# A change to a kernel

A Trainium2 kernel in raw Bass. Each change is traced through the code before it is run; then its result is given, and at the end why.

## The inputs

From the reference program:

~~~python
kernel_name = 'mk_early_fusion_embed_d4_tok_img768_r4_b00562'
~~~

The reference program's inputs, by name, type and shape:

~~~text
x: float32 [16, 3, 84, 84]
x_txt: int32 [16, 77]
L0_tok_conv_w: float32 [192, 3, 16, 16]
L0_tok_conv_b: float32 [192]
L0_tok_pos_table: float32 [1024, 192]
L0_txt_token_embeddings: float32 [50257, 192]
L0_attn_position_embeds: float32 [511, 192]
L0_attn_Wq: float32 [4, 48, 192]
L0_attn_Wk: float32 [4, 48, 192]
L0_attn_bk: float32 [768]
L0_attn_Wv: float32 [4, 48, 48]
L0_attn_bv: float32 [192]
L0_attn_r_kernel: float32 [192, 12, 64]
L0_attn_r_w_bias: float32 [12, 64]
L0_attn_r_r_bias: float32 [12, 64]
L0_attn_Wo: float32 [192, 192]
L0_attn_bo: float32 [192]
L0_attn_gamma: float32 [192]
L0_attn_beta: float32 [192]
L0_ffn_slots: float32 [64, 192]
L0_ffn_scale: float32 [64]
L0_ffn_fc1_weight: float32 [64, 192, 768]
L0_ffn_fc1_bias: float32 [64, 768]
L0_ffn_fc2_weight: float32 [64, 768, 192]
L0_ffn_fc2_bias: float32 [64, 192]
L0_ffn_norm_weight: float32 [192]
L1_attn_ln1_g: float32 [192]
L1_attn_ln1_b: float32 [192]
L1_attn_in_proj_w: float32 [192, 768]
L1_attn_conv_w: float32 [384, 4]
L1_attn_conv_b: float32 [384]
L1_attn_out_proj_w: float32 [384, 192]
L1_attn_ln2_g: float32 [192]
L1_attn_ln2_b: float32 [192]
L1_attn_qkv_w: float32 [192, 576]
L1_attn_qkv_b: float32 [576]
L1_attn_attn_proj_w: float32 [192, 192]
L1_attn_attn_proj_b: float32 [192]
L1_attn_ln3_g: float32 [192]
L1_attn_ln3_b: float32 [192]
L1_attn_ffn1_w: float32 [192, 768]
L1_attn_ffn1_b: float32 [768]
L1_attn_ffn2_w: float32 [768, 192]
L1_attn_ffn2_b: float32 [192]
L1_ffn_router_w: float32 [8, 192]
L1_ffn_w1: float32 [8, 512, 192]
L1_ffn_w2: float32 [8, 192, 512]
L2_attn_w_q: float32 [192, 768]
L2_attn_w_k: float32 [192, 768]
L2_attn_w_v: float32 [192, 768]
L2_attn_w_o: float32 [768, 192]
L2_attn_b_o: float32 [192]
L2_ffn_in_weight: float32 [768, 192]
L2_ffn_in_bias: float32 [768]
L2_ffn_out_weight: float32 [768, 192]
L3_attn_W_qkv: float32 [192, 576]
L3_attn_b_qkv: float32 [576]
L3_ffn_router_w: float32 [8, 192]
L3_ffn_w1: float32 [8, 192, 768]
L3_ffn_b1: float32 [8, 768]
L3_ffn_w2: float32 [8, 768, 192]
L3_ffn_b2: float32 [8, 192]
~~~

## The kernel

This version passes the check below. Parts that the changes do not touch are left out, as marked.

~~~python
from contextlib import ExitStack, contextmanager
import numpy as np
import concourse.bass as bass
from concourse import mybir
F32 = mybir.dt.float32
I32 = mybir.dt.int32
ACT = mybir.ActivationFunctionType
ALU = mybir.AluOpType
AX = mybir.AxisListType
NB = 16
T = 102
NPATCH = 25
D = 192
KD = 96
GB = 4
NG = NB // GB
TG = GB * T
HEADS = 12
HPU = 3
UPB = HEADS // HPU
TU = HPU * T
FF = 768
FT = FF // 128
NSLOT = 64
NE = 8
# ... lines 26 to 30 left out
QUADS = 16
NREL = 2 * T - 1
# ... lines 33 to 51 stand in the diff
class Count:
    def __init__(self, who, notes):
# ... lines 54 to 58 left out
    def now(self, name):
        n = self.total.get(name, 0) + self.turn.get(name, 0)
        per = self.per.get(name, 0)
        return n + self.i * per if self.i is not None and per else n
# ... lines 63 to 65 left out
    def take(self, name, by=1):
        self.one(name, by)
        return self.now(name)
    def bank(self, banks):
        n = self.turns_of_banks.get(banks, 0)
        self.turns_of_banks[banks] = n + 1
        return banks[n % len(banks)]
# ... lines 73 to 90 left out
def build(nc, t, out, scratch, flat, notes):
    rows_in = nc.dram_tensor("rows_in", (T * NB, 2 * TILE), F32, kind="Internal").ap()
    rows_out = nc.dram_tensor("rows_out", (2 * T * NB + TILES * TILE, D), F32, kind="Internal").ap()
    ctx = ExitStack()
    with ctx:
        def sb(name, shape, dt=F32):
            return ctx.enter_context(nc.sbuf_tensor(name, shape, dt))
        sem = {}
# ... lines 99 to 102 left out
        KT, HT = KZ[:, 0, :, :], KZ[:, 1, :, :]
        KALL = KZ[:].rearrange("p a k t -> p (a k) t")
        V = sb("V", [T, GB * HEADS * 64])
        WM = sb("WM", [128, 10752])
        SLOTS = sb("SLOTS", [128, 5760])
        AREA = sb("AREA", [128, 13620])
        H = sb("H", [T, NB, D])
# ... lines 110 to 112 left out
        QT = sb("QT", [128, 6, TG])
# ... lines 114 to 162 left out
        flat_kt = KT.rearrange("p k t -> p (k t)")
        flat_ht = HT.rearrange("p k t -> p (k t)")
        XG, XTG = ([flat_kt[:, 2 * TILE * j:2 * TILE * (j + 1)] for j in js]
# ... lines 166 to 175 stand in the diff
            return WM[:, 0:NE * n * D].rearrange("p (e w) -> p e w", e=NE)
        def first_weights(r, n):
            c = r * (FF + FF // 2)
# ... lines 179 to 181 left out
        ident = sb("ident", [128, 128])
        ones = sb("ones", [128, 128])
        marked = sb("marked", [1, 8])
        amarked = sb("amarked", [1, 8])
# ... lines 186 to 196 left out
        LG = sb("LG", [T, NB, NE])
        E1 = [QT[0:T, j, 0:NB * NE].rearrange("p (b e) -> p b e", b=NB) for j in range(6)]
# ... lines 199 to 216 stand in the diff
            at = [0]
            def piece(parts, *shape):
                n = int(np.prod(shape))
                ap = AREA[0:parts, at[0]:at[0] + n]
# ... lines 221 to 240 left out
        posE = ON[0][0:NPATCH, 2 * D:4 * D].rearrange("p (a d) -> p a d", a=2)
        slS = sb("slS", [NSLOT, 1])
# ... lines 243 to 250 stand in the diff
        win1, wout1 = a1(KD, 2, 2 * INNER), a1(128, CT3, D)
        cw1, cb1 = a1(128, CT3, KCONV), a1(128, CT3)
# ... lines 253 to 259 left out
        a2 = area()
        a2(KD, 2, NB * T)
        wq2, wk2, wv2 = a2(KD, 2, FF), a2(KD, 2, FF), a2(KD, 2, FF)
        wo2, bo2 = a2(128, 6, D), a2(T, D)
# ... lines 264 to 270 stand in the diff
        for r in range(WRING):
            signal(f"expert_in{r}", f"expert_used{r}")
        for r in range(XRING):
            signal(f"gathered{r}")
        for r in range(YRING):
            signal(f"scattered{r}")
        signal("patches_loaded", "ids_loaded", "words_loaded", "words_behind", "w0_loaded", "w1_loaded", "w2_loaded",
# ... lines 278 to 288 left out
               "exp_ready",
               "pr_ready", "pr_stored", "pos_loaded0", "pos_loaded1", "pos_used",
# ... lines 291 to 299 stand in the diff
        def head(buf, h, per_tile, dk, cols):
            unit, j = h // HPU, h % HPU
            p = (unit % per_tile) * (128 // per_tile)
            return buf[p:p + dk, (unit // per_tile) * HPU + j, cols]
        def cols(bb):
            return slice(bb * T, (bb + 1) * T)
# ... lines 306 to 308 left out
        SCORES, VALUES = (SBANKS + XBANKS[:1], SBANKS), (OBANKS[:1] + XBANKS[1:], OBANKS[:1])
# ... lines 310 to 325 left out
        def _(sp):
            at = Count("sp", notes)
            def load(dst, src, name):
                sp.dma_start(dst, src).then_inc(sem[name], at.one(name, 16))
# ... lines 330 to 352 left out
            with at.loop(sp, NG) as g:
                for bb in range(GB):
# ... lines 355 to 359 left out
                    sp.wait_ge(sem["pr_stored"], at.now("pr_stored"))
                    if bb < 2:
                        sp.wait_ge(sem["pos_used"], at.now("pos_used"))
# ... lines 363 to 365 left out
                    for r0, r1 in ROW_PARTS:
                        shifted = bass.AP(tensor=flat.tensor,
                                          offset=(g * GB + bb) * (T * row) + (T - 1) + r0 * (row - 1),
# ... lines 369 to 397 left out
            sp.dma_start(second_weights(I1 // 128), t["m1w2"].rearrange("e p f d -> p e (f d)")
                         ).then_inc(sem["second_loaded"], 16)
            def store_rows(layer):
                for g in range(NG):
                    sp.wait_ge(sem["rows_ready"], at.take("rows_ready"))
                    for c0, c1, to in ((0, D, 0), (TILE, D, D)):
                        for p0, p1 in ROW_PARTS:
                            there = rows_in.rearrange("(t b) d -> t b d", b=NB)[p0:p1, g * GB:(g + 1) * GB, to:to + c1 - c0]
                            sp.dma_start(there, XS[layer][p0:p1, g * GB:(g + 1) * GB, c0:c1]
                                         ).then_inc(sem["rows_stored"], 16)
                sp.wait_ge(sem["rows_stored"], at.take("rows_stored", STORED))
            def load_experts(w1, n):
                sp.wait_ge(sem["experts_known"], at.take("experts_known"))
# ... lines 411 to 421 left out
                for r in range(WRING):
                    if r != (TILES - 1) % WRING:
                        at.one(f"expert_used{r}")
# ... lines 425 to 445 stand in the diff
            with at.loop(sp, NG) as g:
                sp.wait_ge(sem["out_ready"], at.take("out_ready"))
                for p0, p1 in ROW_PARTS:
                    sp.dma_start(out[p0:p1, bass.ds(g * GB, GB), :], H[p0:p1, bass.ds(g * GB, GB), :]
# ... lines 450 to 452 left out
        def _(pool):
            at = Count("pool", notes)
            def step(ins):
                ins.then_inc(sem["pool_step"], at.one("pool_step"))
                pool.wait_ge(sem["pool_step"], at.now("pool_step"))
# ... lines 458 to 461 left out
            step(pool.affine_select(out=ident[:], in_=ident[:], compare_op=ALU.not_equal, fill=1.0, base=0,
                                    pattern=[[-1, 128]], channel_multiplier=1))
# ... lines 464 to 497 left out
            pool.wait_ge(sem["power_out"], at.now("power_out"))
            for half in range(2):
                pool.memset(KZ[64 - 64 * half:128 - 64 * half, half, :, :], 0.0
                            ).then_inc(sem["halves_cleared"], at.one("halves_cleared"))
            pool.wait_ge(sem["halves_cleared"], at.now("halves_cleared"))
# ... lines 503 to 505 left out
            pool.iota(NAMES[:], pattern=[[NB * T, 2], [1, NB]], base=1, channel_multiplier=NB,
                      allow_small_or_imprecise_dtypes=True)
            pool.iota(SPILL[:], pattern=[[TILE, TILES]], base=2 * NB * T + 1, channel_multiplier=1,
                      allow_small_or_imprecise_dtypes=True)
# ... lines 510 to 516 left out
            for buf, n in ((YTF, NSLOT), (YTH, NSLOT // 2)):
                pool.memset(buf[:, n * NB:(n + 1) * NB], 0.0).then_inc(sem["yt_padded"], 1)
# ... lines 519 to 521 left out
            pool.tensor_copy(PICK.rearrange("p (s c) -> p s c", s=NSLOT), ident[0:NSLOT, 0:NSLOT].unsqueeze(2).to_broadcast([NSLOT, NSLOT, 32])
                             ).then_inc(sem["yt_padded"], 1)
            pool.wait_ge(sem["fc1_used1"], fills_of(1))
# ... lines 525 to 535 stand in the diff
            pool.wait_ge(sem["area_cleared"], 1)
            step(pool.memset(wqk1, 0.0))
            pool.wait_ge(sem["w1_loaded"], 16 * W1_LOADS)
            for k in range(2):
                for q in range(2):
                    dst = wqk1[:, k, q * 384:(q + 1) * 384].rearrange("p (j u d) -> p u j d", j=HPU, d=32)
                    src = wqkv1[:, k, q * D:(q + 1) * D].rearrange("p (u j d) -> p u j d", j=HPU, d=16)
                    last = pool.tensor_copy(dst[:, :, :, 0:16], src)
            last.then_inc(sem["padded"], 1)
# ... lines 545 to 558 left out
            pool.wait_ge(sem["gated"], at.now("gated") + CT3)
            pool.wait_ge(sem["power_out"], at.now("power_out"))
            pool.memset(KZ[:], 0.0).then_inc(sem["halves_cleared"], at.one("halves_cleared"))
            pool.wait_ge(sem["halves_cleared"], at.now("halves_cleared"))
            def attention_inputs():
                with at.loop(pool, NG - 1):
                    powers(1)
                    probabilities()
# ... lines 567 to 575 stand in the diff
                                            bounds_check=NB * T - 1, oob_is_err=False
                                            ).then_inc(sem[f"gathered{i % XRING}"], 16)
                pool.wait_ge(sem["rows_stored"], loads * STORED)
                pool.wait_ge(sem["tokens_known"], at.take("tokens_known"))
                for i in range(XRING):
                    gather(i)
                pool.wait_ge(sem["targets_known"], at.take("targets_known"))
                for i in range(TILES):
                    pool.wait_ge(sem["y_ready"], at.take("y_ready"))
                    pool.indirect_dma_start(rows_out, bass.IndirectOffsetOnAxis(ap=TARGET[:, i:i + 1], axis=0),
                                            YO[i % YRING], None,
                                            bounds_check=2 * NB * T + TILES * TILE - 1, oob_is_err=False
                                            ).then_inc(sem[f"scattered{i % YRING}"], 16)
# ... lines 589 to 594 left out
            for r in range(YRING):
                pool.wait_ge(sem[f"scattered{r}"], 16 * len(range(r, TILES, YRING)))
            for half in range(2):
                pool.memset(KZ[64 - 64 * half:128 - 64 * half, half, :, :], 0.0
                            ).then_inc(sem["halves_cleared"], at.one("halves_cleared"))
            pool.wait_ge(sem["halves_cleared"], at.now("halves_cleared"))
# ... lines 601 to 606 left out
        def _(dve):
            at = Count("dve", notes)
            at.one("yt_ready")
            tt, ts, stt = dve.tensor_tensor, dve.tensor_scalar, dve.scalar_tensor_tensor
            def step(ins):
                ins.then_inc(sem["vector_step"], at.one("vector_step"))
                dve.wait_ge(sem["vector_step"], at.now("vector_step"))
            def give(ins, name):
                ins.then_inc(sem[name], at.one(name))
            def full(k):
                dve.wait_ge(sem[f"bank_full{k}"], at.take(f"bank_full{k}"))
                return psum[k]
            def mark(name):
                n = at.bank(MARKS)
                give(dve.memset(marked[:, n:n + 1], 0.0), name)
            def free(ins, k):
                ins.then_inc(sem[f"bank_free{k}"], at.one(f"bank_free{k}"))
                dve.wait_ge(sem[f"bank_free{k}"], at.now(f"bank_free{k}"))
# ... lines 625 to 632 left out
            def wide(ap, n):
                return ap.unsqueeze(2).to_broadcast([ap.shape[0], ap.shape[1], n])
# ... lines 635 to 643 left out
            def layernorm(src, dst, eps=EPS, name=None, stats=None):
                statistics(stats or src)
                power(ts(VE[:], MV[:, :, 1], eps, None, ALU.add))
                if name:
                    dve.wait_ge(sem["xn_taken"], at.now(name))
                for bb in range(GB):
                    last = ts(dst(bb), src(bb), MV[:, bb, 0:1], RS[:, bb:bb + 1], ALU.subtract, ALU.mult)
                if name:
                    give(last, name)
                    dve.wait_ge(sem[name], at.now(name))
# ... lines 654 to 657 left out
            def group(buf, g):
                return buf[:, bass.ds(g * GB, GB), :]
# ... lines 660 to 670 left out
            def h_of(g):
                return lambda bb: H[:, bass.ds(g * GB + bb, 1), :].rearrange("p o d -> p (o d)")
# ... lines 673 to 699 left out
                        dve.wait_ge(sem["values_ready"], at.take("values_ready"))
                        src = psum[k][:, 0:3 * T].rearrange("p (k t) -> p k t", k=3)
                        give(dve.tensor_copy(OT[n // UPB % 2][:, tile:tile + 3, :], src), "values_taken")
                        dve.wait_ge(sem["values_taken"], at.now("values_taken"))
# ... lines 704 to 814 left out
            def between_groups(g):
                def between(s):
                    if g + 1 < NG:
                        if s == 4:
                            begin_a0(g + 1)
                        if s == 6:
                            turn_a0(g + 1)
                        if s == 8:
                            keep_a0(g + 1)
                    else:
                        if s == 4:
                            begin_d(0)
                        if s == 6:
                            turn_d(0, 0, True)
                        if s == 8:
                            lengths_d(0)
                        if s == 10:
                            inverse_d(0)
# ... lines 833 to 940 left out
            dve.wait_ge(sem["padded"], 1)
            give(ts(bqk1[:, 0:3], bqk1[:, 0:3], -0.25, None, ALU.mult), "scaled")
            def prepare_c1(g):
                layernorm(h_of(g), a_of(g))
                power(ts(VE[:], MV[:, :, 1], 1.0 + EPS, EPS * EPS, ALU.mult, ALU.add))
                dve.wait_ge(sem["xn_taken"], at.now("xn_ready"))
# ... lines 947 to 949 left out
                dve.wait_ge(sem["xn_ready"], at.now("xn_ready"))
# ... lines 951 to 999 left out
            mark("attn1_done")
            def logits(g):
                k = at.bank(OBANKS)
                o = full(k)[0:T, 0:GB * NE].rearrange("p (b e) -> p b e", b=GB)
                free(dve.tensor_copy(LG[:, bass.ds(g * GB, GB), :], o), k)
# ... lines 1005 to 1010 stand in the diff
                step(tt(E1[0], E1[0], wide(E2[1][:], NE), ALU.mult))
            def best_two():
                dve.wait_ge(sem["tables_ready"], 1)
                order = ORDER[:].unsqueeze(1).to_broadcast([T, NB, NE])
                step(dve.tensor_copy(E1[2], E1[0]))
                for n in range(2):
                    step(dve.tensor_reduce(E2[0][:], E1[2], AX.X, ALU.max))
                    step(tt(E1[3], E1[2], wide(E2[0][:], NE), ALU.is_equal))
                    step(tt(E1[3], E1[3], order, ALU.mult))
                    step(dve.tensor_reduce(E2[1][:], E1[3], AX.X, ALU.max))
# ... lines 1021 to 1081 stand in the diff
                def outputs(i):
                    k = at.bank(OBANKS)
# ... lines 1084 to 1090 stand in the diff
                        turned_rows(i)
                    if i >= 2:
                        outputs(i - 2)
                for r in range(YRING):
# ... lines 1095 to 1101 stand in the diff
                        prepare(g + 1)
                    logits(g)
            route(prepare_rows(0))
            probabilities()
            mark("router_ready")
            best_two()
# ... lines 1108 to 1121 stand in the diff
                layernorm(h_of(g), xn, name="xn_ready")
                step(tt(group(H, g), group(H, g), spread(bo2), ALU.add))
            def attend_2(g):
                values(V, 64, None)
                attention(64, False, lambda bb, o, k: free(tt(h_of(g)(bb), h_of(g)(bb), o, ALU.add), k))
            def mlp_2(g):
                pairs(lambda bb, o: tt(h_of(g)(bb), h_of(g)(bb), o, ALU.add))
            def attend_3(g):
# ... lines 1130 to 1137 left out
                o = full(k)[0:T, 0:TG].rearrange("p (b t) -> p b t", b=GB)
                free(stt(PT[0][:], o, float(np.float32(1) / np.sqrt(np.float32(D))),
# ... lines 1140 to 1145 stand in the diff
            in_turns(prepare_h, attend_3, lambda: prepare_rows(1)(0))
# ... lines 1147 to 1162 stand in the diff
        def _(act):
            at = Count("act", notes)
            activation = act.activation
            def give(ins, name):
                ins.then_inc(sem[name], at.one(name))
            def full(k):
                act.wait_ge(sem[f"bank_full{k}"], at.take(f"bank_full{k}"))
                return psum[k]
            def free(ins, k):
                give(ins, f"bank_free{k}")
# ... lines 1173 to 1175 left out
            def mark(name):
                n = at.bank(MARKS)
                give(activation(amarked[:, n:n + 1], ident[0:1, 0:1], ACT.Copy), name)
# ... lines 1179 to 1187 left out
            def hidden(tiles, func, bias, src_ready=None):
                for m in range(tiles):
                    k = at.bank(FBANKS)
# ... lines 1191 to 1196 stand in the diff
                    if bias is not None:
                        e = act.value_load(EXPERTS[0:1, i:i + 1], min_val=0, max_val=NE - 1)
                    for j in range(2):
                        k = at.bank(FBANKS)
                        src = full(k)
                        dst = HG[i % HRING][:, j * (n // 2):(j + 1) * (n // 2)]
# ... lines 1203 to 1229 left out
            for k in TBANKS + XBANKS:
                act.sem_inc(sem[f"bank_free{k}"], 1)
# ... lines 1232 to 1237 left out
            act.wait_ge(sem["scaled"], 2)
# ... lines 1239 to 1241 left out
            with at.loop(act, NG) as g:
# ... lines 1243 to 1257 left out
                def pos_rows(bb, first=0, n=len(POS_PAIRS), banks=XBANKS):
                    if first == 0:
                        act.wait_ge(sem["pr_stored"], at.now("pr_ready") * 32 + 32)
# ... lines 1261 to 1306 left out
            act.wait_ge(sem["padded"], 1)
            act.wait_ge(sem["scaled"], 3)
# ... lines 1309 to 1341 left out
            act.wait_ge(sem["w2_loaded"], 16 * W2_LOADS)
# ... lines 1343 to 1356 left out
            with at.loop(act, NG) as g:
                turned(XT)
                for dst in range(4):
                    k = at.bank(XBANKS)
                    free(activation((QT, KT)[dst // 2][0:KD, dst % 2, :], full(k)[0:KD, 0:TG], ACT.Identity,
# ... lines 1362 to 1371 stand in the diff
            at = Count("pe", notes)
            def claim(banks, k=None):
                k = at.bank(banks) if k is None else k
                pe.wait_ge(sem[f"bank_free{k}"], at.now(f"bank_full{k}") + 1)
                return k, psum[k]
            def filled(ins, k):
                ins.then_inc(sem[f"bank_full{k}"], at.one(f"bank_full{k}"))
                return k, at.now(f"bank_full{k}")
            def moved(*fillings):
                for k, n in fillings:
                    pe.wait_ge(sem[f"bank_free{k}"], n + 1)
# ... lines 1383 to 1436 left out
            def attention(per_tile, dv, wo, v_moved, pos=None):
                pt_moved = {}
                banks, places = SCORES[bool(pos)], VALUES[bool(pos)]
                before = at.now("values_taken")
                parts = 3 if dv == 16 else 6
                def taken(f):
                    pe.wait_ge(sem["values_taken"], before + f + 1)
                for s in range(STEPS):
                    if s < UNITS:
                        bb, unit = s // UPB, s % UPB
                        k = banks[s % len(banks)]
                        if s < len(banks):
                            pe.wait_ge(sem[f"bank_free{k}"], at.now(f"bank_full{k}") + 1)
# ... lines 1450 to 1486 left out
                            last.then_inc(sem["values_ready"], 1)
# ... lines 1488 to 1522 left out
            pe.wait_ge(sem["halves_cleared"], at.take("halves_cleared", 2))
# ... lines 1524 to 1661 left out
            pe.wait_ge(sem[f"bank_free{y_moved[0]}"], at.now(f"bank_full{y_moved[0]}") + 1)
# ... lines 1663 to 1681 left out
            pe.wait_ge(sem["padded"], 1)
            def zeros_there(n):
                pe.wait_ge(sem["halves_cleared"], at.take("halves_cleared", n))
# ... lines 1685 to 1716 left out
            def router_inputs(w, layer):
                for g in range(NG):
                    xt(XS[layer][:, g * GB:(g + 1) * GB, :], in_twos)
                    k, p = claim(OBANKS)
                    for bb in range(GB):
# ... lines 1722 to 1744 stand in the diff
                turns, hidden, used = {}, {}, []
                pe.wait_ge(sem["second_loaded"], 16 * (layer + 1))
                pe.wait_ge(sem["experts_known"], at.take("experts_known"))
# ... lines 1748 to 1756 left out
                def first(i):
# ... lines 1758 to 1793 left out
            pe.wait_ge(sem["router_ready"], at.take("router_ready"))
# ... lines 1795 to 1800 left out
            pe.wait_ge(sem["w2_loaded"], 16 * W2_LOADS)
            pe.wait_ge(sem["halves_cleared"], at.take("halves_cleared", 2))
# ... lines 1803 to 1819 left out
            with at.loop(pe, NG) as g:
# ... lines 1821 to 1828 left out
                for bb in range(GB):
                    last = product(p[0:T, cols(bb)], [(KT[0:KD, part, cols(bb)], QT[0:KD, part, cols(bb)])
                                                      for part in range(2)])
                moved(*v_moved, filled(last, k))
# ... lines 1833 to 1852 stand in the diff
    rows = lambda v, n=T: np.ascontiguousarray(np.broadcast_to(v, (n,) + v.shape))
# ... lines 1854 to 1864 left out
    decay = np.where(far >= 0, np.float32(0.99) ** far.astype(np.float32), np.float32(0)).astype(np.float32)
# ... lines 1866 to 1925 left out
~~~

## The check

Each version is built for the chip and then run in the instruction-level simulator with its race detector on. The run must end, and the outputs must be finite and agree with the reference within bounds. A version can fail by a data race, a semaphore race, a deadlock, NaN or inf, wrong values, a read of memory that it has not written, or a refusal by the build. The simulator fills memory that was never written with NaN and refuses most reads of bytes that still belong to an earlier tile. The race detector takes semaphore waits and drains, with what follows from them, as order. Queue order serves between TensorE's matmuls and transposes, except in the row-tile case below; on another engine it does not order a compute instruction's write after an earlier compute instruction's read, whatever the distance. It also counts as data races, when nothing orders them, two engines on one PSUM bank and 32-partition quadrant, reads included; two matmuls from different row tiles of one tiling mode into one bank and quadrant; and two Pool instructions in which different Q7 cores both read or both write the same 16 partitions, the cores being counted from each operand's start partition. A wait on an engine's compute instruction covers its earlier compute instructions. Most reads of SBUF or PSUM bytes last written under another tensor's name are refused, padding included.

## Change 1, to the kernel above

~~~diff
--- before.py
+++ after.py
@@ -33,19 +33,21 @@
 VOCAB = 50257
 KP = 768
 EPS = 1e-5
+ROUND = 1.5 * 2.0 ** 23
 YTC = 3 * NSLOT // 2 * NB + 2 * NB
 QRING = 3
 TILE = 128
 PICKS = 2 * NB
 TILES = (2 * NB * T + NE * (TILE - 1)) // TILE
 XRING, WRING, YRING, HRING = 7, 5, 4, 2
+HALVES = 2 * TILES
 POS_PAIRS = ((0, 1), (3, 4), (2, 6), (5, 9), (7, 8), (10, 11))
 POS_STEPS = (0, 1, 2, 3, 4, 5)
 VECTOR_TILES = (1, 4)
 MARKS = tuple(range(8))
 W0_LOADS = 16 * (12 + 3 + 7)
 W1_LOADS = 6 + 8 + 8
-W2_LOADS = 8 + 7
+W2_LOADS = 8 + 6
 ROW_PARTS = ((0, 96), (96, T))
 STORED = NG * 2 * 2 * 16
 SBANKS, TBANKS, OBANKS, XBANKS, FBANKS = (0, 1), (2, 3), (4, 5), (6, 7), (2, 3, 6, 7)
@@ -166,10 +168,8 @@
                    for js in (range(XRING), range(XRING, XRING + 2)))
         YO = [flat_ht[:, HRING * FF + j * D:HRING * FF + (j + 1) * D] for j in range(YRING)]
         HG = [flat_ht[:, j * FF:(j + 1) * FF] for j in range(HRING)]
-        ONEHOT = [buf[0:T, 0:NB * TILE].rearrange("p (b s) -> p b s", b=NB) for buf in (V, flat_ht)]
-        WORTH = AREA[0:T, 0:PICKS * 2 * TILES].rearrange("p (j n) -> p j n", j=PICKS)
-        REACHED = AREA[0:T, PICKS * 2 * TILES:PICKS * (3 * TILES + 1)].rearrange("p (j n) -> p j n", j=PICKS)
-        HIGH = flat_kt[0:T, 0:PICKS * TILES].rearrange("p (j n) -> p j n", j=PICKS)
+        ONEHOT = flat_kt[0:T, 0:PICKS * TILE // 2].rearrange("p (j s) -> p j s", j=PICKS)
+        NAMED = AREA[0:T, 0:PICKS * HALVES].rearrange("p (j n) -> p j n", j=PICKS)
         XS = [V[:].rearrange("p (b d) -> p b d", b=NB), SLOTS[0:T, 0:NB * D].rearrange("p (b d) -> p b d", b=NB)]
         YB = [WM[0:T, c * NB * D:(c + 1) * NB * D].rearrange("p (b d) -> p b d", b=NB) for c in range(2)]
         def second_weights(n):
@@ -199,18 +199,23 @@
         E2 = [sb(f"E2_{j}", [T, NB]) for j in range(3)]
         RUN = sb("RUN", [T, NE])
         ORDER = sb("ORDER", [T, NE])
-        WT8 = AREA[0:NE, 2 * NB * T:3 * NB * T].rearrange("p (b t) -> p b t", b=NB)
         spare = [QT[:, j, NB * NE:TG] for j in range(6)]
         CUM = sb("CUM", [T, 3, 4 + NE])
-        PLACE, GATES, REACH = (spare[0][0:T, 32 * j:32 * (j + 1)] for j in range(3))
-        COUNT, SHARES, FULL8 = (spare[0][0:T, 96 + NE * j:96 + NE * (j + 1)] for j in range(3))
+        PLACE, HALF_TILE = (spare[0][0:T, 32 * j:32 * (j + 1)] for j in range(2))
+        COUNT, SHARES, FULL8, BASE = (spare[0][0:T, 96 + NE * j:96 + NE * (j + 1)] for j in range(4))
         MORE = spare[0][0:T, 128:128 + 13 * NE].rearrange("p (e n) -> p e n", e=NE)
         PAST = spare[1][0:T, 0:TILES * NE].rearrange("p (n e) -> p n e", e=NE)
+        BOTH = spare[1][0:T, 0:PICKS * NE].rearrange("p (c b e) -> p c b e", c=2, b=NB)
+        PICKED = QT[0:T, 4:6, 0:NB * NE].rearrange("p c (b e) -> p c b e", b=NB)
         EXPERT = spare[2][0:T, 0:TILES]
+        TABLE = spare[2][0:HALVES, 64:64 + TILE // 2]
+        padded = lambda buf, c: buf[0:T, c:c + 24 * NE].rearrange("p (b e) -> p b e", e=NE)
+        MASKED, SUMA, SUMB = padded(spare[4], 0), padded(spare[5], 0), padded(spare[3], 72)
+        MASK = MASKED[:, 8:24, :]
         CHOICE, EMPTY = spare[3][:, 0:TILES], spare[3][:, TILES:2 * TILES]
         TOKEN, TARGET = sb("TOKEN", [128, TILES], I32), sb("TARGET", [128, TILES], I32)
         EXPERTS = sb("EXPERTS", [1, TILES], I32)
-        GATE = sb("GATE", [128, TILES])
+        GATES = sb("GATES", [T, PICKS])
         NAMES = sb("NAMES", [T, PICKS])
         SPILL = sb("SPILL", [128, TILES])
         def area():
@@ -243,8 +248,9 @@
         early = sb("early", [128, 2 * NSLOT + D])
         slT = early[0:KD, 0:2 * NSLOT].rearrange("p (k s) -> p k s", k=2)
         nw0 = early[0:T, 2 * NSLOT:]
-        BEFORE, WITHIN = early[0:T, 0:T], early[0:T, 2 * NSLOT:2 * NSLOT + TILE]
-        STEPS34 = early[0:T, 2 * NSLOT + TILE:2 * NSLOT + TILE + TILES + 1]
+        BEFORE, WITHIN = early[0:T, 0:T], early[0:T, 2 * NSLOT:2 * NSLOT + TILE // 2]
+        STEPS66 = early[0:T, 2 * NSLOT + TILE // 2:2 * NSLOT + TILE // 2 + HALVES]
+        STEPS33 = early[0:T, 2 * NSLOT + TILE // 2 + HALVES:2 * NSLOT + TILE // 2 + HALVES + TILES]
         fb2 = sb("fb2", [KD, 2, NSLOT])
         a1 = area()
         XALL = a1(KD, 2, NB * T)
@@ -264,7 +270,8 @@
         wi2, bi2, wu2 = a2(KD, 2, FF), a2(128, FT), a2(128, FT, D)
         wqkv3, bqk3, bv3 = a2(KD, 2, 3 * D), a2(KD, 4), a2(T, D)
         decay = a2(T, T)
-        rt3, bb1, bb2 = a2(KD, 2, NE), a2(128, NE, FT), a2(NE, D)
+        rt3, bb1 = a2(KD, 2, NE), a2(128, NE, FT)
+        B2 = AREA[:, 2 * NB * T + 2 * FF:2 * NB * T + 2 * FF + NE * D].rearrange("p (e d) -> p e d", e=NE)
         psum = [ctx.enter_context(nc.psum_tensor(f"bank{k}", [128, 512], F32)) for k in range(8)]
         for k in range(8):
             signal(f"bank_full{k}", f"bank_free{k}")
@@ -291,9 +298,10 @@
                "conv_ready", "gate_ready", "gated",
                "slot_in", "yt_ready", "yt_padded",
                "bias_loaded", *(f"{w}_{x}{j}" for w in ("fc1", "fc2") for x in ("loaded", "used") for j in range(QRING)),
-               "rows_ready", "rows_stored", "mask_ready", "experts_known", "places_ready", "gates_ready",
-               "onehot_ready", "tokens_known", "targets_known", "tables_ready", "second_loaded",
-               "y_ready", "y_loaded", "moe_done", "halves_cleared", "values_ready", "values_taken", "scaled",
+               "rows_ready", "rows_stored", "mask_ready", "ahead_ready", "experts_known", "places_ready",
+               "names_ready", "onehot_ready", "onehot_behind", "tokens_known", "targets_known", "tables_ready",
+               "second_loaded", "biases_loaded", "gelu_loaded",
+               "y_ready", *(f"y_loaded{g}" for g in range(NG)), "moe_done", "halves_cleared", "values_ready", "values_taken", "scaled",
                "attn0_done", "attn1_done",
                "router_ready", "out_ready", "out_stored")
         block = ctx.enter_context(nc.Block())
@@ -425,21 +433,25 @@
             def load_outputs():
                 for r in range(YRING):
                     sp.wait_ge(sem[f"scattered{r}"], at.take(f"scattered{r}", 16 * len(range(r, TILES, YRING))))
-                for c in range(2):
-                    half = rows_out[c * T * NB:(c + 1) * T * NB].rearrange("(t b) d -> t b d", b=NB)
-                    for p0, p1 in ROW_PARTS:
-                        sp.dma_start(YB[c][p0:p1], half[p0:p1]).then_inc(sem["y_loaded"], 16)
+                for g in range(NG):
+                    b = slice(g * GB, (g + 1) * GB)
+                    for c in range(2):
+                        half = rows_out[c * T * NB:(c + 1) * T * NB].rearrange("(t b) d -> t b d", b=NB)
+                        for p0, p1 in ROW_PARTS:
+                            sp.dma_start(YB[c][p0:p1, b], half[p0:p1, b]).then_inc(sem[f"y_loaded{g}"], 16)
             sp.wait_ge(sem["attn1_done"], 1)
             load_area(((wq2, "q2", KD), (wk2, "k2", KD), (wv2, "v2", KD), (wo2, "o2", 128),
                        (wi2, "in2", KD), (wu2, "up2", 128), (wqkv3, "qkv3", KD), (rt3, "router3", KD),
                        (bo2, "o2_b", 0), (bi2, "in2_b", 0), (bqk3, "qk3_b", 0), (bv3, "v3_b", 0),
-                       (decay, "decay", 0), (bb1, "m3b1", 0), (bb2, "m3b2", 0)), "w2_loaded")
+                       (decay, "decay", 0), (bb1, "m3b1", 0)), "w2_loaded")
             store_rows(0)
             load_experts(t["m1w1"], I1)
             load_outputs()
             sp.wait_ge(sem["moe_done"], 1)
             sp.dma_start(second_weights(FT), t["m3w2"].rearrange("e p f d -> p e (f d)")
                          ).then_inc(sem["second_loaded"], 16)
+            every_row = bass.AP(tensor=t["m3b2"].tensor, offset=0, ap=[[0, 128], [D, NE], [1, D]])
+            sp.dma_start(B2, every_row).then_inc(sem["biases_loaded"], 16)
             store_rows(1)
             load_experts(t["m3w1"], FF)
             load_outputs()
@@ -525,11 +537,13 @@
             pool.wait_ge(sem["fc2_used1"], fills_of(1))
             pool.wait_ge(sem["fc1_used2"], fills_of(2))
             pool.wait_ge(sem["fc2_used2"], fills_of(2))
-            step(pool.iota(STEPS34, pattern=[[1, TILES + 1]], base=0, channel_multiplier=0,
+            step(pool.iota(STEPS33, pattern=[[1, TILES]], base=0, channel_multiplier=0,
                            allow_small_or_imprecise_dtypes=True))
-            step(pool.iota(WITHIN, pattern=[[1, TILE]], base=0, channel_multiplier=0,
+            step(pool.iota(STEPS66, pattern=[[1, 2], [2, TILES]], base=0, channel_multiplier=0,
                            allow_small_or_imprecise_dtypes=True))
-            step(pool.tensor_scalar(WITHIN, WITHIN, 1.0 / TILE, -1.0, ALU.mult, ALU.add))
+            step(pool.iota(WITHIN, pattern=[[1, TILE // 2]], base=0, channel_multiplier=0,
+                           allow_small_or_imprecise_dtypes=True))
+            step(pool.tensor_scalar(WITHIN, WITHIN, 2.0 / TILE, 0.0, ALU.mult, ALU.add))
             pool.affine_select(out=BEFORE, in_=ones[0:T, 0:T], compare_op=ALU.is_ge, fill=0.0, base=-1,
                                pattern=[[1, T]], channel_multiplier=-1).then_inc(sem["tables_ready"], 1)
             pool.memset(bqk1, 0.0).then_inc(sem["area_cleared"], 1)
@@ -567,9 +581,17 @@
                 powers(1)
                 probabilities()
             def expert_rows(loads):
+                add = lambda dst, a, b: pool.tensor_tensor(dst[:, 8:24, :], a, b, ALU.add)
+                pool.wait_ge(sem["mask_ready"], at.take("mask_ready"))
+                step(add(SUMA, MASKED[:, 7:23, :], MASKED[:, 6:22, :]))
+                step(add(SUMB, SUMA[:, 8:24, :], SUMA[:, 6:22, :]))
+                step(add(SUMA, SUMB[:, 8:24, :], SUMB[:, 4:20, :]))
+                add(SUMB, SUMA[:, 8:24, :], SUMA[:, 0:16, :]).then_inc(sem["ahead_ready"], 1)
                 pool.wait_ge(sem["places_ready"], at.take("places_ready"))
-                pool.tensor_tensor(WORTH[:, :, TILES:2 * TILES], HIGH, GATES.unsqueeze(2).to_broadcast([T, PICKS, TILES]),
-                                   ALU.mult).then_inc(sem["gates_ready"], 1)
+                for j in (16, 24):
+                    pool.tensor_tensor(ONEHOT[:, j:j + 8, :], PLACE[:, j:j + 8].unsqueeze(2).to_broadcast([T, 8, TILE // 2]),
+                                       WITHIN.unsqueeze(1).to_broadcast([T, 8, TILE // 2]), ALU.is_equal
+                                       ).then_inc(sem["onehot_behind"], 1)
                 def gather(i):
                     pool.indirect_dma_start(XG[i % XRING], None, rows_in,
                                             bass.IndirectOffsetOnAxis(ap=TOKEN[:, i:i + 1], axis=0),
@@ -1005,6 +1027,8 @@
             def probabilities():
                 step(dve.tensor_reduce(E2[0][:], LG[:], AX.X, ALU.max))
                 give(tt(E1[0], LG[:], wide(E2[0][:], NE), ALU.subtract), "probs_in")
+                for buf in (MASKED, SUMA, SUMB):
+                    step(dve.memset(buf[:, 0:8, :], 0.0))
                 dve.wait_ge(sem["exp_ready"], at.take("exp_ready"))
                 step(dve.tensor_reduce(E2[0][:], E1[0], AX.X, ALU.add))
                 step(dve.reciprocal(E2[1][:], E2[0][:]))
@@ -1021,61 +1045,65 @@
                     step(tt(E1[4 + n], order, wide(E2[1][:], NE), ALU.is_equal))
                     if n == 0:
                         step(stt(E1[2], E1[4], -2.0, E1[2], ALU.mult, ALU.add))
-                step(tt(E1[2], E1[4], E1[5], ALU.add))
-                give(dve.tensor_reduce(COUNT, E1[2].rearrange("p b e -> p e b"), AX.X, ALU.add), "mask_ready")
-                step(tt(E1[1], E1[0], E1[2], ALU.mult))
-            def share():
+                step(tt(MASK, E1[4], E1[5], ALU.add))
+                give(dve.tensor_reduce(COUNT, MASK.rearrange("p b e -> p e b"), AX.X, ALU.add), "mask_ready")
+            def gates(share):
+                step(tt(E1[1], E1[0], MASK, ALU.mult))
+                share(E1[1])
                 step(dve.tensor_reduce(E2[0][:], E1[1], AX.X, ALU.add))
                 step(dve.reciprocal(E2[1][:], E2[0][:]))
                 step(tt(E1[1], E1[1], wide(E2[1][:], NE), ALU.mult))
-            def places(layer):
+                step(tt(BOTH, PICKED, E1[1].unsqueeze(1).to_broadcast([T, 2, NB, NE]), ALU.mult))
+                step(dve.tensor_reduce(GATES[:], BOTH.rearrange("p c b e -> p (c b) e"), AX.X, ALU.add))
+            def places(between=None):
                 dve.wait_ge(sem["mask_ready"], at.now("mask_ready"))
-                by_pick = lambda ap, c: ap[:, NB * c:NB * (c + 1)]
-                for c in range(2):
-                    step(tt(E1[0], E1[4 + c], E1[1], ALU.mult))
-                    step(dve.tensor_reduce(by_pick(GATES, c), E1[0], AX.X, ALU.add))
+                if between:
+                    between()
                 k = at.bank(OBANKS)
                 o = full(k)[0:T, :]
-                step(ts(SHARES, o[:, NB * NE:NB * NE + NE], 1.0 / TILE, None, ALU.mult))
-                step(tt(MORE, wide(SHARES, 13), STEPS34[:, 0:13].unsqueeze(1).to_broadcast([T, NE, 13]), ALU.is_gt))
+                step(ts(SHARES, o[:, 0:NE], 1.0 / TILE, None, ALU.mult))
+                step(tt(MORE, wide(SHARES, 13), STEPS33[:, 0:13].unsqueeze(1).to_broadcast([T, NE, 13]), ALU.is_gt))
                 step(dve.tensor_reduce(CUM[:, 0, 4:], MORE, AX.X, ALU.add))
                 step(tt(CUM[:, 1, 4:], CUM[:, 0, 4:], CUM[:, 0, 3:3 + NE], ALU.add))
                 step(tt(CUM[:, 2, 4:], CUM[:, 1, 4:], CUM[:, 1, 2:2 + NE], ALU.add))
                 step(tt(FULL8, CUM[:, 2, 4:], CUM[:, 2, 0:NE], ALU.add))
-                step(tt(PAST, wide(STEPS34[:, 0:TILES], NE), FULL8.unsqueeze(1).to_broadcast([T, TILES, NE]),
-                        ALU.is_ge))
+                step(tt(BASE, FULL8, CUM[:, 0, 4:], ALU.subtract))
+                free(stt(BASE, o[:, NE:2 * NE], 1.0 / TILE, BASE, ALU.mult, ALU.add), k)
+                dve.wait_ge(sem["ahead_ready"], at.take("ahead_ready"))
+                step(stt(E1[3], SUMB[:, 8:24, :], 1.0 / TILE, BASE.unsqueeze(1).to_broadcast([T, NB, NE]),
+                         ALU.mult, ALU.add))
+                step(tt(BOTH, PICKED, E1[3].unsqueeze(1).to_broadcast([T, 2, NB, NE]), ALU.mult))
+                step(dve.tensor_reduce(PLACE, BOTH.rearrange("p c b e -> p (c b) e"), AX.X, ALU.add))
+                step(ts(HALF_TILE, PLACE, 2.0, 1.0 / TILE - 0.5, ALU.mult, ALU.add))
+                step(ts(HALF_TILE, HALF_TILE, ROUND, -ROUND, ALU.add, ALU.add))
+                give(stt(PLACE, PLACE, 2.0, HALF_TILE, ALU.mult, ALU.subtract), "places_ready")
+                dve.wait_ge(sem["places_ready"], at.now("places_ready"))
+                for first in range(0, PICKS, 8):
+                    if first < PICKS // 2:
+                        give(tt(ONEHOT[:, first:first + 8, :], wide(PLACE[:, first:first + 8], TILE // 2),
+                                WITHIN.unsqueeze(1).to_broadcast([T, 8, TILE // 2]), ALU.is_equal), "onehot_ready")
+                    for j in range(first, first + 8):
+                        last = ts(NAMED[:, j, :], STEPS66, HALF_TILE[:, j:j + 1], NAMES[:, j:j + 1],
+                                  ALU.is_equal, ALU.mult)
+                    give(last, "names_ready")
+                step(tt(PAST, wide(STEPS33, NE), FULL8.unsqueeze(1).to_broadcast([T, TILES, NE]), ALU.is_ge))
                 step(dve.tensor_reduce(EXPERT, PAST, AX.X, ALU.add))
                 give(ts(EXPERTS[:], EXPERT[0:1], float(NE - 1), None, ALU.min), "experts_known")
-                step(tt(FULL8, FULL8, CUM[:, 0, 4:], ALU.subtract))
-                ranks = o[:, 0:NB * NE].rearrange("p (b e) -> p b e", b=NB)
-                free(stt(E1[3], ranks, 1.0 / TILE, FULL8.unsqueeze(1).to_broadcast([T, NB, NE]), ALU.mult, ALU.add), k)
-                for c in range(2):
-                    step(tt(E1[0], E1[4 + c], E1[3], ALU.mult))
-                    step(dve.tensor_reduce(by_pick(PLACE, c), E1[0], AX.X, ALU.add))
-                steps = STEPS34.unsqueeze(1).to_broadcast([T, PICKS, TILES + 1])
-                step(tt(REACHED, wide(PLACE, TILES + 1), steps, ALU.is_ge))
-                give(tt(HIGH, REACHED[:, :, 0:TILES], REACHED[:, :, 1:TILES + 1],
-                        ALU.subtract), "places_ready")
-                dve.wait_ge(sem["places_ready"], at.now("places_ready"))
-                step(tt(WORTH[:, :, 0:TILES], HIGH, wide(NAMES[:], TILES), ALU.mult))
-                step(dve.tensor_reduce(REACH, REACHED, AX.X, ALU.add))
-                step(tt(PLACE, PLACE, REACH, ALU.subtract))
-                dve.wait_ge(sem["rows_stored"], (layer + 1) * STORED)
-                for c in range(2):
-                    for half in range(2):
-                        b = slice(half * (NB // 2), (half + 1) * (NB // 2))
-                        give(tt(ONEHOT[c][:, b, :], wide(by_pick(PLACE, c)[:, b], TILE),
-                                WITHIN.unsqueeze(1).to_broadcast([T, NB // 2, TILE]), ALU.is_equal), "onehot_ready")
                 k = at.bank(OBANKS)
-                o = full(k)
-                named = o[:, 0:TILES]
+                free(dve.tensor_copy(TABLE, full(k)[0:HALVES, 0:TILE // 2]), k)
+                k = at.bank(OBANKS)
+                named = full(k)[:, 0:TILES]
                 step(ts(CHOICE, named, float(NB * T + 1), float(-NB * T), ALU.is_ge, ALU.mult))
                 step(tt(CHOICE, CHOICE, named, ALU.add))
                 give(ts(TOKEN[:], CHOICE, -1.0, 0.0, ALU.add, ALU.max), "tokens_known")
                 step(stt(EMPTY, named, 0.0, SPILL[:], ALU.is_equal, ALU.mult))
                 give(stt(TARGET[:], named, -1.0, EMPTY, ALU.add, ALU.add), "targets_known")
-                free(dve.tensor_copy(GATE[:], o[:, TILES:2 * TILES]), k)
-            def experts():
+                mark(f"bank_free{k}")
+                dve.wait_ge(sem[f"bank_free{k}"], at.now(f"bank_free{k}"))
+            def experts(biases=None):
+                if biases:
+                    dve.wait_ge(sem["biases_loaded"], 16)
+                dve.wait_ge(sem["experts_known"], at.now("experts_known"))
                 def turned_rows(i):
                     k = at.bank(SBANKS)
                     free(dve.tensor_copy(XTG[i % 2], full(k)[:, 0:2 * TILE]), k)
@@ -1084,7 +1112,11 @@
                     src = full(k)[:, 0:D]
                     if i >= YRING:
                         dve.wait_ge(sem[f"scattered{i % YRING}"], at.take(f"scattered{i % YRING}", 16))
-                    give(ts(YO[i % YRING], src, GATE[:, i:i + 1], None, ALU.mult), "y_ready")
+                    if biases:
+                        e = dve.value_load(EXPERTS[0:1, i:i + 1], min_val=0, max_val=NE - 1)
+                        give(tt(YO[i % YRING], src, biases(e), ALU.add), "y_ready")
+                    else:
+                        give(dve.tensor_copy(YO[i % YRING], src), "y_ready")
                     mark(f"bank_free{k}")
                 for i in range(TILES + 2):
                     if i < TILES:
@@ -1095,7 +1127,11 @@
                     at.one(f"scattered{r}", 16)
             def add_outputs(g):
                 for c in range(2):
-                    step(tt(group(H, g), group(H, g), group(YB[c], g), ALU.add))
+                    for bb in range(GB):
+                        y = YB[c][:, bass.ds(g * GB + bb, 1), :].rearrange("p o d -> p (o d)")
+                        last = stt(h_of(g)(bb), y, GATES[:, bass.ds(NB * c + g * GB + bb, 1)], h_of(g)(bb),
+                                   ALU.mult, ALU.add)
+                    step(last)
             def route(prepare):
                 for g in range(NG):
                     if g + 1 < NG:
@@ -1108,14 +1144,17 @@
             k = at.bank(OBANKS)
             o = full(k)[0:T, 0:NB * NE].rearrange("p (b e) -> p e b", e=NE)
             free(dve.tensor_reduce(RUN[:], o, AX.X, ALU.add), k)
-            step(ts(RUN[:], RUN[:], -1.0, 1.0 - 0.9, ALU.add, ALU.mult))
-            step(ts(RUN[:], RUN[:], 1.0, 0.01, ALU.add, ALU.add))
-            step(dve.reciprocal(RUN[:], RUN[:]))
-            step(tt(E1[1], E1[1], RUN[:].unsqueeze(1).to_broadcast([T, NB, NE]), ALU.mult))
-            share()
-            places(0)
+            def by_load(shares):
+                step(ts(RUN[:], RUN[:], -1.0, 1.0 - 0.9, ALU.add, ALU.mult))
+                step(ts(RUN[:], RUN[:], 1.0, 0.01, ALU.add, ALU.add))
+                step(dve.reciprocal(RUN[:], RUN[:]))
+                step(tt(shares, shares, RUN[:].unsqueeze(1).to_broadcast([T, NB, NE]), ALU.mult))
+            places()
+            gates(by_load)
             experts()
-            dve.wait_ge(sem["y_loaded"], 4 * 16)
+            def outputs_loaded(g, layer):
+                dve.wait_ge(sem[f"y_loaded{g}"], (layer + 1) * 4 * 16)
+            outputs_loaded(0, 0)
             dve.wait_ge(sem["w2_loaded"], 16 * W2_LOADS)
             def prepare_a2(g):
                 add_outputs(g)
@@ -1140,6 +1179,8 @@
                          decay.unsqueeze(1).to_broadcast([T, GB, T]), ALU.mult, ALU.mult), k)
                 mlp_2(g)
             prepare_a2(0)
+            for g in range(1, NG):
+                outputs_loaded(g, 0)
             in_turns(prepare_a2, attend_2, lambda: prepare_h(0))
             mark("moe_done")
             in_turns(prepare_h, mlp_2, lambda: prepare_h(0))
@@ -1147,16 +1188,11 @@
             route(prepare_rows(1))
             probabilities()
             best_two()
-            share()
-            mark("router_ready")
-            places(1)
-            for first in range(0, NB, 2):
-                k = at.bank(OBANKS)
-                o = full(k)[0:T, 0:2 * D].rearrange("p (b d) -> p b d", b=2)
-                free(tt(H[:, first:first + 2, :], H[:, first:first + 2, :], o, ALU.add), k)
-            experts()
-            dve.wait_ge(sem["y_loaded"], 2 * 4 * 16)
+            places()
+            gates(lambda shares: None)
+            experts(lambda e: B2[:, bass.ds(e, 1), :].rearrange("p o d -> p (o d)"))
             for g in range(NG):
+                outputs_loaded(g, 1)
                 add_outputs(g)
                 mark("out_ready")
         @block.scalar
@@ -1191,6 +1227,8 @@
                     src = full(k)[:, 0:TG]
                     free(activation(HT[:, m, :], src, func, bias=0.0 if bias is None else bias(m)), k)
             def expert_hidden(n, func, bias=None):
+                give(activation(amarked[:, 0:1], ident[0:1, 0:1], func), "gelu_loaded")
+                act.wait_ge(sem["gelu_loaded"], at.now("gelu_loaded"))
                 if bias is not None:
                     act.wait_ge(sem["experts_known"], at.now("experts_known") + 2)
                 for i in range(TILES):
@@ -1362,10 +1400,6 @@
                                     bias=bqk3[:, dst:dst + 1]), k)
             router_inputs()
             exponentials(E1[0], name="exp_ready")
-            for first in range(0, NB, 4):
-                k = at.bank(TBANKS)
-                src = full(k)[0:NE, 0:TG].rearrange("p (b t) -> p b t", b=4)
-                free(activation(WT8[:, first:first + 4, :], src, ACT.Copy), k)
             expert_hidden(FF, ACT.Gelu, lambda e, m: bb1[:, bass.ds(e, 1), m])
         @block.tensor
         def _(pe):
@@ -1722,23 +1756,24 @@
                         last = product(p[0:T, bb * NE:(bb + 1) * NE], token_rows(XT, bb, w, 0, NE))
                     filled(last, k)
             def ranks():
-                mask = E1[2].rearrange("p b e -> p (b e)")
                 pe.wait_ge(sem["mask_ready"], at.take("mask_ready"))
                 k, p = claim(OBANKS)
-                pe.matmul(p[0:T, NB * NE:NB * NE + NE], ones[0:T, 0:T], COUNT, start=True, stop=True)
-                pe.matmul(p[0:T, 0:NB * NE], BEFORE, mask, start=True, stop=False)
-                for b in range(1, NB):
-                    last = pe.matmul(p[0:T, b * NE:NB * NE], ones[0:T, 0:T], mask[:, 0:(NB - b) * NE],
-                                     start=False, stop=b == NB - 1)
-                filled(last, k)
+                pe.matmul(p[0:T, 0:NE], ones[0:T, 0:T], COUNT, start=True, stop=True)
+                filled(pe.matmul(p[0:T, NE:2 * NE], BEFORE, COUNT, start=True, stop=True), k)
             def tables():
                 k, p = claim(OBANKS)
-                pe.wait_ge(sem["gates_ready"], at.take("gates_ready"))
                 for j in range(PICKS):
-                    if j % (NB // 2) == 0:
-                        pe.wait_ge(sem["onehot_ready"], at.take("onehot_ready"))
-                    last = pe.matmul(p[:, 0:2 * TILES], ONEHOT[j // NB][:, j % NB, :], WORTH[:, j, :],
+                    if j % 8 == 0:
+                        pe.wait_ge(sem["names_ready"], at.take("names_ready"))
+                        onehot = "onehot_ready" if j < PICKS // 2 else "onehot_behind"
+                        pe.wait_ge(sem[onehot], at.take(onehot))
+                    last = pe.matmul(p[0:HALVES, 0:TILE // 2], NAMED[:, j, :], ONEHOT[:, j, :],
                                      start=j == 0, stop=j == PICKS - 1)
+                moved(filled(last, k))
+                k, p = claim(OBANKS)
+                for h in range(2):
+                    last = pe.matmul(p[64 * h:64 * h + 64, 0:TILES], TABLE,
+                                     ident[0:HALVES, h * TILES:(h + 1) * TILES], start=True, stop=True)
                 filled(last, k)
             def experts(n, layer):
                 per, w2 = n // 128 // 2, second_weights(n // 128)
@@ -1833,20 +1868,7 @@
                 pairs(lambda bb: [(PT[0][:, bb, :], V[:, bb * D:(bb + 1) * D])])
             router_inputs(rt3, 1)
             ranks()
-            pe.wait_ge(sem["router_ready"], at.take("router_ready"))
-            w_moved = []
-            for first in range(0, NB, 4):
-                k, p = claim(TBANKS)
-                for j in range(4):
-                    last = pe.transpose(p[0:NE, cols(j)], E1[1][:, first + j, :], ident[0:T, 0:T])
-                w_moved.append(filled(last, k))
-            moved(*w_moved[-2:])
             tables()
-            for first in range(0, NB, 2):
-                k, p = claim(OBANKS)
-                for j in range(2):
-                    last = pe.matmul(p[0:T, j * D:(j + 1) * D], WT8[:, first + j, :], bb2, start=True, stop=True)
-                filled(last, k)
             experts(FF, 1)
 def laid_out(i):
     a = {k: np.asarray(v) for k, v in i.items()}
~~~

### Trace

1. The hunks in order.
 - Constants: TILES = (3264+1016)//128 = 33, HALVES = 66, ROUND = 12582912, W2_LOADS 15→14.
 - Views: ONEHOT moves to flat_kt columns 0:2048, NAMED goes to AREA 0:2112, and HIGH, WORTH and REACHED go.
 - New QT spare views: TABLE, MASKED, SUMA, SUMB, BOTH, BASE, HALF_TILE. GATES becomes its own tensor.
 - `early` is recut; B2 is laid over AREA 4800:6336.
 - Semaphores: ahead_ready, names_ready, onehot_behind, biases_loaded, gelu_loaded and y_loaded0..3 are new; gates_ready goes.
 - SP: outputs load per group, and B2 loads by broadcast.
 - Pool: new iotas, prefix sums over b, half of ONEHOT.
 - DVE: zero pads, gates, places, experts, per-group add_outputs, layer-1 tail.
 - ACT: a preload of `func` in `expert_hidden`; the WT8 copies are removed.
 - PE: short ranks, two-stage tables; transposes and bias matmuls are removed.

2. Do the QT views collide? A spare is 408−128 = 280 columns.
 - spare[0]: PLACE 0:32, HALF_TILE 32:64, COUNT to BASE 96:128, MORE 128:232.
 - spare[3]: CHOICE and EMPTY 0:66, SUMB 72:264. spare[4] and spare[5]: 0:192 each.
 - spare[2]: EXPERT 0:33, TABLE 64:128.
 - spare[1]: BOTH 0:256 and PAST 0:264 overlap, but they follow each other on DVE: the BOTH reduction is a `step`, PAST is reduced into EXPERT by a `step`, and gates writes BOTH later. Disjoint where it matters.

3. `early` has 128+192 = 320 columns: BEFORE 0:102, WITHIN 128:192, STEPS66 192:258, STEPS33 258:291. All are written by Pool, with `step`, before the affine_select that raises tables_ready. DVE waits for that in best_two, and Pool reads WITHIN itself after its own step.

4. Prefix sums. With b at row 8+b: SUMA = M[b-1]+M[b-2]; SUMB spans four; SUMA spans eight; SUMB spans sixteen. Rows 0:8 of all three buffers are zeroed by stepped memsets in probabilities, before mask_ready. Pool waits mask_ready (1, then 2), steps between the adds, and the last raises ahead_ready. DVE waits it before reading SUMB. The layer-1 memsets come after DVE's layer-0 ahead_ready wait, so Pool's reads are covered.

5. Ranks. PE gives total COUNT in 0:8 and counts of earlier tokens in 8:16. BEFORE[p,i] is 1 for i>p, so as lhsT it sums p<t. Two start=True matmuls share a bank; the PSUM page of the Trainium skill says that start flag clears bits and not data, and nothing accumulates afterwards. Rank = earlier tokens + same token at earlier b, which is unique per expert.

6. Rounding. 2·PLACE = m + w/64 with w 0..63. Adding 1/128−0.5 gives m−63/128 for w=0 and m+63/128 for w=63, so ±ROUND yields m, fp32 being the engine's arithmetic. PLACE becomes w/64, and WITHIN is w·2/128: equality is exact. HALF_TILE reaches at most 65, inside STEPS66.

7. Is the table's layout right? The STEPS66 pattern [[1,2],[2,33]] puts h+2n at h·33+n. The accumulation fills p[0:66, 0:64]; DVE copies it to TABLE. Then out[64h+w, n] = TABLE[h·33+n, w] through ident columns h·33..: slot 64h+w of tile n. The operands start at partition 0 with K=66, so both matmuls span the same rows. Their outputs lie in quadrants 0–1 and 2–3, and all 128 partitions of `named` are written.

8. Waits of tables(). names_ready is taken at j=0,8,16,24 and given four times. onehot_ready is taken twice, given twice by DVE for first=0,8. onehot_behind is taken twice, given twice by Pool for 16,24. Layer 1 continues the counts. `moved(filled(last, k))` holds PE until the TABLE copy frees that bank.

9. OBANKS: PE now makes one more claim per routing and DVE makes one more at.bank, in the same position (ranks, table, named). The layer-1 removals are eight on both sides; TBANKS loses four on PE and on ACT. The rotations stay in step. The last bank is released by `mark`, a DVE instruction behind all readers of `named`.

10. Does ONEHOT in flat_kt clash with XG (0:1792) and XTG (1792:2304)? Gathers wait tokens_known, which follows PE's table matmuls through DVE's full(k). XTG is written by DVE after that same wait. Earlier KT readers on PE are covered by the ranks bank before places_ready, which Pool also waits. No clash.

11. The DVE rows_stored wait is gone. It protected V, which ONEHOT no longer overwrites. Pool still waits `rows_stored` before gathering, so later V writers stay behind by way of the experts.

12. Is B2's region free? The a2 order gives 0:3264, wq2 to 4800, wk2 to 6336: B2 lies exactly on wk2. SP loads it after moe_done, which DVE marks after the last attend_2, so PE's wk2 reads are finished. DVE waits biases_loaded 16. The source AP strides [0,128],[192,8],[1,192] fit an (8,192) array at offset 0; the printed lines do not show m3b2's declaration, although the former bb2 was [NE, D]. The load count agrees: 8 plus bo2, bi2, bqk3, bv3, decay, bb1.

13. Layer-1 outputs: `dve.value_load(EXPERTS...)` follows the wait on experts_known at 2. tt takes one PSUM and one SBUF input, within the PSUM input rule. ACT already loads the same 33 values and uses dynamic slices.

14. add_outputs: each group receives 2·2·16 = 64 per layer. DVE waits y_loaded0 before prepare_a2(0) and the other three before the loop; layer 1 waits 128 each. Layer-1 loads follow moe_done, hence all layer-0 waits. Each c ends in a step, so c=1 reads finished H rows. The gate is a [T,1] pointer scalar at a register offset on DVE; ACT's bb1 bias is the printed analogue. GATES is rewritten only after prepare_a2 has read it, on the same engine with steps.

15. Gates: E1[0] is no longer overwritten in places, so E1[0]·MASK is still the picked probabilities. by_load scales before normalising, as formerly. Scaling after the scatter and adding b2 inside the expert gives gate·(W2h+b2), the same sum. Layer 1's router_ready mark and wait both go.

16. The ACT preload writes amarked column 0 and waits its own semaphore at 1, then 2: harmless.

17. Nothing found fails. The riskiest access is ONEHOT/NAMED shared among Pool, DVE and PE; the line that closes it is `pe.wait_ge(sem[onehot], at.take(onehot))` with names_ready. What remains is builder acceptance of the dynamic pointer scalar and of the DVE value loads. The forecast is a pass.

Verdict before the run: it passes the check (chance of passing: 77 in 100).

### Result

The version was refused by the build.

~~~text
AssertionError: tensor_tensor on nc.gpsimd: is_equal with in0 dt.float32, in1 dt.float32 and out dt.float32 has no Pool-engine datapath: with a floating-point out the Pool engine runs only pow, or add, subtract and mult on floating-point inputs (neuron-cc: NCC_IBIR766 "the Pool engine only supports pow/add/subtract/mult for float TensorTensor", or NCC_IXCG966 / NCC_IXCG083 when in0 is a 32- or 64-bit integer); use nc.vector.tensor_tensor
  line 1936, in program: build(nc, t, out, scratch, flat, notes)
  line 464, in build: @block.gpsimd
  line 616, in _: expert_rows(1)
  line 592, in expert_rows: pool.tensor_tensor(ONEHOT[:, j:j + 8, :], PLACE[:, j:j + 8].unsqueeze(2).to_broadcast([T, 8, TILE // 2]),
~~~

## Trying a fix

The message refuses `tensor_tensor` on `nc.gpsimd` with `is_equal` and three float32 operands: with a floating-point output the Pool engine runs only pow, add, subtract and mult there. The change set this off in `expert_rows`, where `for j in (16, 24)` makes Pool compare `PLACE` with `WITHIN` into `ONEHOT`. The former Pool line was a mult, and the new prefix sums use add, so those are within the rule. Step 17 named builder acceptance as open only for the pointer scalar and the value loads. A repair can supply picks 16 to 31 from an engine that has the comparison. The vector engine already builds picks 0 to 15 with the same `tt`, so it takes all four eights, and `tables()` must then take `onehot_ready` four times. No printed Pool `tensor_tensor` besides this one compares.

~~~diff
--- before.py
+++ after.py
@@ -300,5 +300,5 @@
                "bias_loaded", *(f"{w}_{x}{j}" for w in ("fc1", "fc2") for x in ("loaded", "used") for j in range(QRING)),
                "rows_ready", "rows_stored", "mask_ready", "ahead_ready", "experts_known", "places_ready",
-               "names_ready", "onehot_ready", "onehot_behind", "tokens_known", "targets_known", "tables_ready",
+               "names_ready", "onehot_ready", "tokens_known", "targets_known", "tables_ready",
                "second_loaded", "biases_loaded", "gelu_loaded",
                "y_ready", *(f"y_loaded{g}" for g in range(NG)), "moe_done", "halves_cleared", "values_ready", "values_taken", "scaled",
@@ -589,8 +589,4 @@
                 add(SUMB, SUMA[:, 8:24, :], SUMA[:, 0:16, :]).then_inc(sem["ahead_ready"], 1)
                 pool.wait_ge(sem["places_ready"], at.take("places_ready"))
-                for j in (16, 24):
-                    pool.tensor_tensor(ONEHOT[:, j:j + 8, :], PLACE[:, j:j + 8].unsqueeze(2).to_broadcast([T, 8, TILE // 2]),
-                                       WITHIN.unsqueeze(1).to_broadcast([T, 8, TILE // 2]), ALU.is_equal
-                                       ).then_inc(sem["onehot_behind"], 1)
                 def gather(i):
                     pool.indirect_dma_start(XG[i % XRING], None, rows_in,
@@ -1080,7 +1076,6 @@
                 dve.wait_ge(sem["places_ready"], at.now("places_ready"))
                 for first in range(0, PICKS, 8):
-                    if first < PICKS // 2:
-                        give(tt(ONEHOT[:, first:first + 8, :], wide(PLACE[:, first:first + 8], TILE // 2),
-                                WITHIN.unsqueeze(1).to_broadcast([T, 8, TILE // 2]), ALU.is_equal), "onehot_ready")
+                    give(tt(ONEHOT[:, first:first + 8, :], wide(PLACE[:, first:first + 8], TILE // 2),
+                            WITHIN.unsqueeze(1).to_broadcast([T, 8, TILE // 2]), ALU.is_equal), "onehot_ready")
                     for j in range(first, first + 8):
                         last = ts(NAMED[:, j, :], STEPS66, HALF_TILE[:, j:j + 1], NAMES[:, j:j + 1],
@@ -1766,6 +1761,5 @@
                     if j % 8 == 0:
                         pe.wait_ge(sem["names_ready"], at.take("names_ready"))
-                        onehot = "onehot_ready" if j < PICKS // 2 else "onehot_behind"
-                        pe.wait_ge(sem[onehot], at.take(onehot))
+                        pe.wait_ge(sem["onehot_ready"], at.take("onehot_ready"))
                     last = pe.matmul(p[0:HALVES, 0:TILE // 2], NAMED[:, j, :], ONEHOT[:, j, :],
                                      start=j == 0, stop=j == PICKS - 1)
~~~

No Pool `tensor_tensor` comparison remains, and the vector engine gives `onehot_ready` four times per routing against four takes by PE. The ranks bank orders the wider write of `flat_kt` behind earlier PE readers, and `tokens_known` still holds the gathers back. The build stopped in the Pool block, so the later blocks may hide a second fault: the vector value loads, the dynamic column of `GATES`, or the preload's write to `amarked` column 0. That keeps the chance moderate. Chance of passing: 73 in 100.

The patched version passed the check.

The pass confirms that the build accepts all blocks and that four gives meet four takes of `onehot_ready`. The patch cures the fault. It gives up the split of `ONEHOT` between Pool and the vector engine, while Pool keeps the prefix sums. Pool's wait on `places_ready` stays, although the later `tokens_known` wait covers it. The patched version was not run on a chip.

## Why change 1 failed

The case is decided by the list of operations that the Pool engine runs in a `tensor_tensor` with a floating-point output; it comes from the build's message. Before the change the only `tensor_tensor` printed in `expert_rows` was a product with `ALU.mult`, and all the comparisons for `ONEHOT` ran on the vector engine. The refusal is about the operation, so no wait or count could have admitted it.

On a chip. The build refuses this version, so no program exists and nothing reaches a chip.

The trace in hindsight. No step tested the operation of the new Pool instruction. Step 8 visited it and counted semaphores only: "onehot_behind is taken twice, given twice by Pool for 16,24". Step 10 asked whether `ONEHOT` collides with `XG` and `XTG`. Both took for granted that Pool runs `ALU.is_equal` between two float tensors, as the vector engine does.

Step 17 is wrong where it leaves builder acceptance open only for the dynamic pointer scalar and the value loads, and so in its forecast of a pass. Both stand in the patched version, which passed.

The neighbours in `expert_rows` gave a hint but not the rule: the removed Pool product used `ALU.mult`, and the new sums use `ALU.add`. The exact rule comes from the message.

Step 3 is wrong on one small point: `BEFORE` is written by the `affine_select` itself, not by a `step` before it, though `tables_ready` still covers it.

To carry over. When a change puts a `tensor_tensor` on Pool, check the ALU operation and the dtypes against what Pool runs: by this message, a floating-point output allows only pow, or add, subtract and mult on floating-point inputs. A compare with a floating-point output is refused there, and the message points to `nc.vector.tensor_tensor`.
